# A change to a kernel

A Trainium2 kernel in raw Bass. Each change is traced through the code before it is run; then its result is given, and at the end why.

## The inputs

From the reference program:

~~~python
kernel_name = 'mk_conv_preact_d2_conv_nhwc16_8150a6'
_drawn_inputs = setup_inputs
def setup_inputs(seed: int = 0):
    np.random.seed(seed)
    _w = jnp.asarray
    def _rec_inputs():
        import jax
        import jax.numpy as jnp
        _gk = jax.random.key(seed)
        x = -7.109e-05 + 0.9999 * jax.random.normal(jax.random.fold_in(_gk, 1), (64, 256, 256, 16), jnp.float32)
        return x
    x = _rec_inputs()
    def _L0_conv_setup():
        import jax, jax.numpy as jnp
        import numpy as np
        from jax import lax
        N, H, W, C = (64, 256, 256, 16)
        O, K = (16, 3)
        key = jax.random.key(seed)
        k_in, k_u, k_v, k_w = jax.random.split(key, 4)
        u = jax.random.normal(k_u, (O, K), dtype=jnp.float32) * np.sqrt(2.0 / (O + K)).astype(np.float32)
        v = jax.random.normal(k_v, (O, K), dtype=jnp.float32) * np.sqrt(2.0 / (O + K)).astype(np.float32)
        w = jax.random.normal(k_w, (O, C), dtype=jnp.float32) * np.sqrt(2.0 / (O + C)).astype(np.float32)
        b = jnp.zeros((O,), dtype=jnp.float32)
        inputs = jax.random.normal(k_in, (N, H, W, C), dtype=jnp.float32)
        return {'inputs': inputs, 'u': u, 'v': v, 'w': w, 'b': b}
    _L0_conv_all = _L0_conv_setup()
    _L0_conv_in = {k: v for k, v in _L0_conv_all.items() if k in ('u', 'v', 'w', 'b', )}
    del _L0_conv_all
    def _L1_conv_setup():
        import jax, jax.numpy as jnp
        import numpy as np
        from jax import lax
        N, H, W, C = (64, 256, 256, 16)
        O, K = (16, 3)
        key = jax.random.key(seed)
        k_in, k_u, k_v, k_w = jax.random.split(key, 4)
        u = jax.random.normal(k_u, (O, K), dtype=jnp.float32) * np.sqrt(2.0 / (O + K)).astype(np.float32)
        v = jax.random.normal(k_v, (O, K), dtype=jnp.float32) * np.sqrt(2.0 / (O + K)).astype(np.float32)
        w = jax.random.normal(k_w, (O, C), dtype=jnp.float32) * np.sqrt(2.0 / (O + C)).astype(np.float32)
        b = jnp.zeros((O,), dtype=jnp.float32)
        inputs = jax.random.normal(k_in, (N, H, W, C), dtype=jnp.float32)
        return {'inputs': inputs, 'u': u, 'v': v, 'w': w, 'b': b}
    _L1_conv_all = _L1_conv_setup()
    _L1_conv_in = {k: v for k, v in _L1_conv_all.items() if k in ('u', 'v', 'w', 'b', )}
    del _L1_conv_all
    return {
        "x": x,
        "L0_conv_u": _L0_conv_in["u"],
        "L0_conv_v": _L0_conv_in["v"],
        "L0_conv_w": _L0_conv_in["w"],
        "L0_conv_b": _L0_conv_in["b"],
        "L1_conv_u": _L1_conv_in["u"],
        "L1_conv_v": _L1_conv_in["v"],
        "L1_conv_w": _L1_conv_in["w"],
        "L1_conv_b": _L1_conv_in["b"],
    }
def setup_inputs(seed=0):
    import zlib
    import numpy as np
    out = dict(_drawn_inputs(seed))
    spreads = {'L0_conv_b': (0.0, 0.1), 'L1_conv_b': (0.0, 0.1)}
    factors = {}
    for name, (base, spread) in spreads.items():
        noise = np.random.default_rng([zlib.crc32(name.encode()), seed]).standard_normal(out[name].shape)
        drawn = base * np.exp(spread * noise) if base else spread * noise
        out[name] = jnp.asarray(drawn.astype(out[name].dtype))
    for name, factor in factors.items():
        out[name] = (out[name] * factor).astype(out[name].dtype)
    return out
~~~

## The kernel

This version passes the check below.

~~~python
from contextlib import ExitStack
import numpy as np
import concourse.bass as bass
from concourse import mybir
IMAGES, H, W, C = 64, 256, 256, 16
P = 128
HALVES = H // P
GN_GROUPS = 8
EPS = 1e-5
TAPS = 3
LAYERS = 2
PX = P // C
SPAN = PX + 2
BANK = 512
BUFS = 4
JOBS = BUFS * LAYERS
GROUPS = IMAGES // BUFS
TILES_W = []
_start = 0
while _start < W:
    _windows = [s for s in range(_start, _start + 4 * PX, PX) if s < W]
    _end = _windows[-1] + PX
    TILES_W.append((_start + (_start > 0), W - 1 if _end == W else _end - 2, _windows))
    _start = W if _end == W else _end - 2
TILES = [(half, *t) for half in range(HALVES) for t in TILES_W]
NT = len(TILES)
T_SLOTS = 3
PS_T, PS_Z, PS_B = 2, 2, 3
LOAD_AT = 6
STORE_AT = 3
EARLY = 2
SEAM_AT = 9
STAT_AT, ROOT_AT = 10, 12
BANDS = list(range(C))
BANDS.insert(SEAM_AT, "seam")
NB = len(BANDS)
ADD_PX = 32
ADDS = HALVES * W // ADD_PX
STATS = HALVES * GN_GROUPS
FILL_FROM = 3
FILL_A = 24
PARAMS = C + 2 * TAPS * C + C + TAPS + 1
def on_scalar(i):
    return i % 3 == 2
ZA = sum(on_scalar(i) for i in range(NT))
ZV = NT - ZA
def z_before(i, scalar):
    return sum(on_scalar(n) == scalar for n in range(i + 1))
def layer_of(k):
    return k % 4 // 2
def buf_of(k):
    return 2 * (k // 4) + k % 2
def build(nc, x, params, shifts, spans, seams, pick, out):
    fp32 = mybir.dt.float32
    ALU = mybir.AluOpType
    ACT = mybir.ActivationFunctionType
    AX = mybir.AxisListType
    x_rows = x.rearrange("n (s p) w c -> n p s (w c)", p=P)
    out_rows = out.rearrange("n (s p) w c -> n p s (w c)", p=P)
    with ExitStack() as ctx:
        def sb(name, shape):
            return ctx.enter_context(nc.sbuf_tensor(name, shape, fp32))
        def sem(name):
            return ctx.enter_context(nc.semaphore(name))
        X = [sb(f"image{b}", [P, HALVES, W * C]) for b in range(BUFS)]
        Z = sb("z", [P, C, HALVES, W])
        R = sb("relu", [P, C, HALVES, W])
        T = sb("transposed", [P, T_SLOTS, BANK])
        band = [sb(f"band{y}", [P, C, P]) for y in range(LAYERS)]
        mix = [sb(f"mix{y}", [P, SPAN, C]) for y in range(LAYERS)]
        seam_w = [sb(f"seam_w{y}", [P, P]) for y in range(LAYERS)]
        par = [sb(f"parameters{y}", [P, PARAMS]) for y in range(LAYERS)]
        shift = sb("shift", [P, TAPS, P])
        span = sb("span", [P, TAPS, SPAN])
        pick_s = sb("pick", [P, 2, GN_GROUPS])
        ones = sb("ones", [P, P])
        seam_z = sb("seam_z", [P, W])
        seam_r = sb("seam_r", [2 * C, W])
        bn = sb("bn", [P, STATS, 2, 3])
        squares = sb("squares", [P, STATS, 2])
        sums = sb("sums", [P, 2, GN_GROUPS])
        picked = sb("picked", [P, 2, GN_GROUPS])
        moments = sb("moments", [P, 2])
        small = sb("small", [P, 6])
        norm = sb("norm", [P, 2, 2])
        seam_mask = Z[:, 0:1, :, :].rearrange("p l s w -> p (l s w)")[:, 0:TAPS * P].rearrange(
            "p (i m) -> p i m", i=TAPS)
        z_flat = Z[:, 1:1 + LAYERS, :, :].rearrange("p l s w -> p l (s w)")
        mixed = [z_flat[:, y, 0:TAPS * C].rearrange("p (j l) -> p j l", j=TAPS) for y in range(LAYERS)]
        part = [z_flat[:, y, TAPS * C:(TAPS + SPAN) * C].rearrange("p (q l) -> p q l", q=SPAN)
                for y in range(LAYERS)]
        scratch = [R[:, 4 * y:4 * y + 4, :, :].rearrange("p l s w -> p (l s w)").rearrange(
            "p (l m) -> p l m", l=C) for y in range(LAYERS)]
        ps_t = [ctx.enter_context(nc.psum_tensor(f"ps_t{i}", [P, BANK], fp32)) for i in range(PS_T)]
        ps_z = [ctx.enter_context(nc.psum_tensor(f"ps_z{i}", [P, BANK], fp32)) for i in range(PS_Z)]
        ps_b = [ctx.enter_context(nc.psum_tensor(f"ps_b{i}", [P, BANK], fp32)) for i in range(PS_B)]
        ps_s = ctx.enter_context(nc.psum_tensor("ps_s", [P, BANK], fp32))
        const_in = sem("const_in")
        image_in = [sem(f"image_in{b}") for b in range(BUFS)]
        image_out = [sem(f"image_out{b}") for b in range(BUFS)]
        ones_set = sem("ones_set")
        built = sem("built")
        set_step = sem("set_step")
        set_step_pool = sem("set_step_pool")
        turned = sem("turned")
        normed = sem("normed")
        z_made = sem("z_made")
        z_vector = sem("z_vector")
        z_scalar = sem("z_scalar")
        seam_in = sem("seam_in")
        banded = sem("banded")
        relued = sem("relued")
        seam_out = sem("seam_out")
        added = sem("added")
        stat_step = sem("stat_step")
        stat_sums = sem("stat_sums")
        rooted = sem("rooted")
        norm_set = sem("norm_set")
        def value(per_job, t, k, count):
            return t * (JOBS * per_job) + (k * per_job + count)
        def grouped(eng, group):
            group(0, True, False)
            with eng.Fori(1, GROUPS - 1) as t:
                group(t, False, False)
            group(GROUPS - 1, False, True)
        block = ctx.enter_context(nc.Block())
        def build_matrices(engine, eng, y, steps):
            wt = par[y][:, 0:C]
            u = par[y][:, C:C + TAPS * C].rearrange("p (l j) -> p j l", j=TAPS)
            v = par[y][:, C + TAPS * C:C + 2 * TAPS * C].rearrange("p (l i) -> p i l", i=TAPS)
            seam_v = par[y][:, PARAMS - 1 - TAPS:PARAMS - 1]
            done = [0]
            def step(instruction):
                done[0] += 1
                instruction.then_inc(steps, 1)
                eng.wait_ge(steps, done[0])
            for j in range(TAPS):
                step(engine.tensor_tensor(mixed[y][:, j, :], wt, u[:, j, :], ALU.mult))
            shape = [P, SPAN, C]
            for j in range(TAPS):
                to = mix[y][:, :, :] if j == 0 else part[y]
                step(engine.tensor_tensor(to, span[:, j, :].unsqueeze(2).to_broadcast(shape),
                                          mixed[y][:, j, :].unsqueeze(1).to_broadcast(shape), ALU.mult))
                if j:
                    step(engine.tensor_tensor(mix[y][:], mix[y][:], part[y], ALU.add))
            shape = [P, C, P]
            for i in range(TAPS):
                to = band[y] if i == 0 else scratch[y]
                step(engine.tensor_tensor(to[:, :, :], shift[:, i, :].unsqueeze(1).to_broadcast(shape),
                                          v[:, i, :].unsqueeze(2).to_broadcast(shape), ALU.mult))
                if i:
                    step(engine.tensor_tensor(band[y][:], band[y][:], scratch[y][:, :, :], ALU.add))
            for i in range(TAPS):
                to = seam_w[y] if i == 0 else part[y].rearrange("p q l -> p (q l)")[:, 0:P]
                step(engine.tensor_tensor(to[:, :], seam_mask[:, i, :],
                                          seam_v[:, i:i + 1].to_broadcast([P, P]), ALU.mult))
                if i:
                    step(engine.tensor_tensor(seam_w[y][:], seam_w[y][:], to[:, :], ALU.add))
            engine.tensor_copy(small_done[y], par[y][:, 0:1]).then_inc(built, 1)
        small_done = [small[:, 4 + y:5 + y] for y in range(LAYERS)]
        @block.sync
        def _(sp):
            for y in range(LAYERS):
                sp.dma_start(par[y][:], params[y]).then_inc(const_in, 16)
            sp.dma_start(shift[:], shifts).then_inc(const_in, 16)
            sp.dma_start(span[:], spans).then_inc(const_in, 16)
            sp.dma_start(seam_mask, seams).then_inc(const_in, 16)
            sp.dma_start(pick_s[:], pick).then_inc(const_in, 16)
            for b in range(BUFS):
                sp.dma_start(X[b][:], x_rows[b]).then_inc(image_in[b], 16)
            def group(t, first, last):
                for k in range(JOBS):
                    sp.wait_ge(banded, value(NB, t, k, 1))
                    for s, p in enumerate((P - 2, 0)):
                        sp.dma_start(seam_z[2 * s * C:2 * (s + 1) * C, :],
                                     Z[p:p + 2, :, s, :]).then_inc(seam_in, 16)
                    sp.wait_ge(relued, value(NB, t, k, NB))
                    for r, (p, s) in enumerate(((P - 1, 0), (0, 1))):
                        sp.dma_start(R[p:p + 1, :, s, :], seam_r[r * C:(r + 1) * C, :]).then_inc(seam_out, 16)
            grouped(sp, group)
        @block.gpsimd
        def _(pool):
            nc.gpsimd.memset(ones[:], 1.0).then_inc(ones_set, 1)
            nc.gpsimd.memset(seam_z[:], 0.0).then_inc(ones_set, 1)
            pool.wait_ge(const_in, 16 * 6)
            build_matrices(nc.gpsimd, pool, 1, set_step_pool)
        @block.tensor
        def _(pe):
            def transposes(t, k, i):
                half, _, _, windows = TILES[i]
                b = buf_of(k)
                if layer_of(k) == 0:
                    pe.wait_ge(image_in[b], (t + 1) * 16)
                else:
                    chunks = (windows[-1] + PX - 1) // ADD_PX + 1
                    pe.wait_ge(added, value(ADDS, t, k - 2 + 1 - 1, half * (ADDS // HALVES) + chunks))
                if not (isinstance(t, int) and t == 0 and k == 0 and i < PS_T):
                    pe.wait_ge(normed, value(NT, t, k, i - PS_T + 1))
                for n, s in enumerate(windows):
                    last = nc.tensor.transpose(ps_t[i % PS_T][:, n * P:(n + 1) * P],
                                               X[b][:, half, s * C:(s + PX) * C], shift[:, 1, :])
                last.then_inc(turned, 1)
            def rows_step(t, k, i):
                _, lo, hi, windows = TILES[i]
                pe.wait_ge(normed, value(NT, t, k, i + 1))
                if i >= PS_Z:
                    scalar = on_scalar(i - PS_Z)
                    pe.wait_ge(z_scalar if scalar else z_vector,
                               value(ZA if scalar else ZV, t, k, z_before(i - PS_Z, scalar)))
                for n, s in enumerate(windows):
                    a, z = max(s - 1, lo), min(s + PX, hi)
                    last = nc.tensor.matmul(
                        ps_z[i % PS_Z][:, (a - lo) * C:(z + 1 - lo) * C],
                        T[:, i % T_SLOTS, n * P:(n + 1) * P],
                        mix[layer_of(k)][:, a - s + 1:z - s + 2, :].rearrange("p q l -> p (q l)"),
                        start=(n == 0), stop=(n == len(windows) - 1), skip_group_check=True)
                last.then_inc(z_made, 1)
            def group(t, first, last):
                for k in range(JOBS):
                    y = layer_of(k)
                    for i in range(NT):
                        if i < NT - PS_T:
                            transposes(t, k, i + PS_T)
                        rows_step(t, k, i)
                        if i >= NT - PS_T and k + 1 < JOBS:
                            transposes(t, k + 1, i + PS_T - NT)
                        elif i >= NT - PS_T and not last:
                            transposes(t + 1, 0, i + PS_T - NT)
                    pe.wait_ge(z_vector, value(ZV, t, k, ZV))
                    pe.wait_ge(z_scalar, value(ZA, t, k, ZA))
                    for m, l in enumerate(BANDS):
                        if m >= PS_B:
                            pe.wait_ge(relued, value(NB, t, k, m - PS_B + 1))
                        elif not (first and k == 0):
                            pe.wait_ge(relued, value(NB, t, k, -NB + (NB - 1 - m) // PS_B * PS_B + m + 1))
                        if l == "seam":
                            pe.wait_ge(seam_in, value(2 * 16, t, k, 2 * 16))
                            nc.tensor.matmul(ps_b[m % PS_B][:, 0:W], seam_w[y][:], seam_z[:],
                                             start=True, stop=True).then_inc(banded, 1)
                        else:
                            nc.tensor.matmul(ps_b[m % PS_B][:], band[y][:, l, :],
                                             Z[:, l, :, :].rearrange("p s w -> p (s w)"),
                                             start=True, stop=True).then_inc(banded, 1)
                        if m == STAT_AT and not (last and k == JOBS - 1):
                            stat_product(t, k + 1)
            def stat_product(t, k):
                pe.wait_ge(stat_step, value(STAT_STEPS, t, k, STAT_SUMS))
                nc.tensor.matmul(ps_s[:, 0:2 * GN_GROUPS], ones[:], sums[:].rearrange("p a g -> p (a g)"),
                                 start=True, stop=True).then_inc(stat_sums, 1)
            pe.wait_ge(const_in, 16 * 6)
            pe.wait_ge(ones_set, 2)
            for i in range(PS_T):
                transposes(0, 0, i)
            stat_product(0, 0)
            pe.wait_ge(built, LAYERS)
            grouped(pe, group)
        @block.scalar
        def _(act):
            def root(t, k):
                act.wait_ge(stat_step, value(STAT_STEPS, t, k, STAT_VAR))
                nc.scalar.activation(small[:, 2:3], small[:, 1:2], ACT.Sqrt).then_inc(rooted, 1)
            def normalise(t, k, i, first):
                n = len(TILES[i][3]) * P
                if i == 0:
                    act.wait_ge(norm_set, value(1, t, k, 1))
                act.wait_ge(turned, value(NT, t, k, i + 1))
                if not (first and k == 0 and i < T_SLOTS):
                    act.wait_ge(z_made, value(NT, t, k, i - T_SLOTS + 1))
                nc.scalar.activation(T[:, i % T_SLOTS, 0:n], ps_t[i % PS_T][:, 0:n], ACT.Identity,
                                     scale=norm[:, k % 2, 0:1], bias=norm[:, k % 2, 1:2]).then_inc(normed, 1)
            def store(t, b):
                act.dma_start(out_rows[t * BUFS + b], X[b][:]).then_inc(image_out[b], 16)
            def load(t, b):
                act.wait_ge(image_out[b], (t + 1) * 16)
                act.dma_start(X[b][:], x_rows[(t + 1) * BUFS + b]).then_inc(image_in[b], 16)
            def z_out(t, k, i):
                half, lo, hi, _ = TILES[i]
                act.wait_ge(z_made, value(NT, t, k, i + 1))
                nc.scalar.activation(
                    Z[:, :, half, lo:hi + 1],
                    ps_z[i % PS_Z][:, 0:(hi + 1 - lo) * C].rearrange("p (q l) -> p l q", l=C),
                    ACT.Identity).then_inc(z_scalar, 1)
            def group(t, first, last):
                for k in range(JOBS):
                    y = layer_of(k)
                    for i in range(NT):
                        if i >= EARLY or (first and k == 0):
                            normalise(t, k, i, first)
                        if i >= 2 and on_scalar(i - 2):
                            z_out(t, k, i - 2)
                        if i == LOAD_AT and layer_of(k - 2) == 1 and not (first and k < 2) and not (
                                last and k > 1):
                            load(t - 1 if k < 2 else t, buf_of((k - 2) % JOBS))
                    for i in range(NT - 2, NT):
                        if on_scalar(i):
                            z_out(t, k, i)
                    if not (first and k == 0):
                        act.wait_ge(added, value(ADDS, t, k, 0))
                    for m, l in enumerate(BANDS):
                        act.wait_ge(banded, value(NB, t, k, m + 1))
                        if l == "seam":
                            nc.scalar.activation(seam_r[:], ps_b[m % PS_B][0:2 * C, 0:W], ACT.Relu,
                                                 bias=par[y][0:2 * C, PARAMS - 1:PARAMS]).then_inc(relued, 1)
                        else:
                            at = C + 2 * TAPS * C + l
                            nc.scalar.activation(R[:, l, :, :].rearrange("p s w -> p (s w)"),
                                                 ps_b[m % PS_B][:], ACT.Relu,
                                                 bias=par[y][:, at:at + 1]).then_inc(relued, 1)
                        if m == STORE_AT and layer_of(k - 1) == 1 and not (first and k == 0):
                            store(t - 1 if k == 0 else t, buf_of((k - 1) % JOBS))
                        if m == ROOT_AT and not (last and k == JOBS - 1):
                            root(t, k + 1)
                        if m >= NB - 1 - EARLY and m < NB - 1 and not (last and k == JOBS - 1):
                            normalise(t, k + 1, m - (NB - 1 - EARLY), False)
            act.wait_ge(const_in, 16 * 6)
            root(0, 0)
            grouped(act, group)
            act.wait_ge(added, IMAGES * LAYERS * ADDS)
            store(GROUPS - 1, BUFS - 1)
            for b in range(BUFS):
                act.wait_ge(image_out[b], GROUPS * 16)
        @block.vector
        def _(dve):
            def z_out(t, k, i):
                half, lo, hi, _ = TILES[i]
                dve.wait_ge(z_made, value(NT, t, k, i + 1))
                nc.vector.tensor_copy(
                    Z[:, :, half, lo:hi + 1],
                    ps_z[i % PS_Z][:, 0:(hi + 1 - lo) * C].rearrange("p (q l) -> p l q", l=C),
                ).then_inc(z_vector, 1)
            def add(t, k, c):
                s, w0 = c // (ADDS // HALVES), c % (ADDS // HALVES) * ADD_PX
                if c == 0:
                    dve.wait_ge(seam_out, value(2 * 16, t, k, 2 * 16))
                x_ch = X[buf_of(k % JOBS)][:, s, w0 * C:(w0 + ADD_PX) * C].rearrange("p (w c) -> p c w", c=C)
                nc.vector.tensor_tensor(x_ch, x_ch, R[:, :, s, w0:w0 + ADD_PX], ALU.add).then_inc(added, 1)
            def stat(t, k, n):
                if n == 0:
                    if layer_of(k) == 0:
                        dve.wait_ge(image_in[buf_of(k % JOBS)], (t + k // JOBS + 1) * 16)
                    else:
                        dve.wait_ge(added, value(ADDS, t, k - 1, 0))
                g, s = n % GN_GROUPS, n // GN_GROUPS
                pair = X[buf_of(k % JOBS)][:, s, :].rearrange("p (w c) -> p w c", c=C)[:, :, 2 * g:2 * g + 2]
                return nc.vector.bn_stats(bn[:, n, :, :].rearrange("p a b -> p (a b)"), pair)
            def norm_of(t, k, last_stat):
                done = [0]
                def step(instruction):
                    done[0] += 1
                    instruction.then_inc(stat_step, 1)
                    dve.wait_ge(stat_step, value(STAT_STEPS, t, k, done[0]))
                per = float(P * HALVES * W * 2 // (P * HALVES * 2))
                means, m2s = bn[:, :, :, 1], bn[:, :, :, 2]
                step(last_stat)
                step(nc.vector.tensor_tensor(squares[:], means, means, ALU.mult))
                step(nc.vector.scalar_tensor_tensor(out=squares[:], in0=squares[:], scalar=per, in1=m2s,
                                                    op0=ALU.mult, op1=ALU.add))
                step(nc.vector.tensor_reduce(sums[:, 0, :], bn[:, :, :, 1].rearrange(
                    "p (s g) a -> p g s a", s=HALVES), AX.XY, ALU.add))
                step(nc.vector.tensor_reduce(sums[:, 1, :], squares[:].rearrange(
                    "p (s g) a -> p g s a", s=HALVES), AX.XY, ALU.add))
                assert done[0] == STAT_SUMS
                dve.wait_ge(stat_sums, value(1, t, k, 1))
                step(nc.vector.tensor_tensor(picked[:].rearrange("p a g -> p (a g)"), ps_s[:, 0:2 * GN_GROUPS],
                                             pick_s[:].rearrange("p a g -> p (a g)"), ALU.mult))
                step(nc.vector.tensor_reduce(moments[:], picked[:], AX.X, ALU.add))
                mean, square = moments[:, 0:1], moments[:, 1:2]
                step(nc.vector.tensor_tensor(small[:, 0:1], mean, mean, ALU.mult))
                step(nc.vector.tensor_scalar(small[:, 3:4], square, small[:, 0:1], EPS,
                                             ALU.subtract, ALU.add))
                step(nc.vector.reciprocal(small[:, 1:2], small[:, 3:4]))
                assert done[0] == STAT_VAR
                dve.wait_ge(rooted, value(1, t, k, 1))
                scale, bias = norm[:, k % 2, 0:1], norm[:, k % 2, 1:2]
                step(nc.vector.tensor_scalar(small[:, 0:1], small[:, 2:3], small[:, 2:3], small[:, 3:4],
                                             ALU.mult, ALU.mult))
                step(nc.vector.tensor_scalar(small[:, 0:1], small[:, 0:1], -0.5, 1.5, ALU.mult, ALU.add))
                step(nc.vector.tensor_tensor(scale, small[:, 0:1], small[:, 2:3], ALU.mult))
                nc.vector.tensor_scalar(bias, mean, scale, -1.0, ALU.mult, ALU.mult).then_inc(norm_set, 1)
                assert done[0] == STAT_STEPS
            def group(t, first, last):
                for k in range(JOBS):
                    fill = []
                    if not (first and k == 0):
                        fill += [("add", c) for c in range(ADDS)]
                    if not (last and k == JOBS - 1):
                        fill += [("stat", n) for n in range(STATS)]
                    early = min(FILL_A, len(fill) - 1)
                    def do(count):
                        for what, n in fill[:count]:
                            if what == "add":
                                add(t, k - 1, n)
                            else:
                                ins = stat(t, k + 1, n)
                                if n == STATS - 1:
                                    norm_of(t, k + 1, ins)
                        del fill[:count]
                    for i in range(NT):
                        if not on_scalar(i):
                            z_out(t, k, i)
                        if i >= FILL_FROM:
                            do(early * (i + 1 - FILL_FROM) // (NT - FILL_FROM)
                               - early * (i - FILL_FROM) // (NT - FILL_FROM))
                    do(len(fill))
            dve.wait_ge(const_in, 16 * 6)
            for n in range(STATS):
                ins = stat(0, 0, n)
            norm_of(0, 0, ins)
            build_matrices(nc.vector, dve, 0, set_step)
            grouped(dve, group)
            for c in range(ADDS):
                add(GROUPS - 1, JOBS - 1, c)
STAT_SUMS, STAT_VAR, STAT_STEPS = 5, 10, 13
def constants():
    row, col = np.arange(P)[:, None], np.arange(P)[None, :]
    shifts = np.stack([row == col + i - 1 for i in range(TAPS)], 1).astype(np.float32)
    px, slot = np.arange(P)[:, None] // C, np.arange(SPAN)[None, :]
    spans = np.stack([px - slot + 2 == j for j in range(TAPS)], 1).astype(np.float32)
    same = (row % C == col % C) & (row < 4 * C) & (col < 2 * C)
    seams = np.stack([same & (row // C - col // C == i) for i in range(TAPS)], 1).astype(np.float32)
    group = (np.arange(P) % C // (C // GN_GROUPS))[:, None] == np.arange(GN_GROUPS)[None, :]
    pick = np.stack([group / (P * HALVES * 2), group / (P * HALVES * 2 * W)], 1).astype(np.float32)
    return {"shifts": shifts, "spans": spans, "seams": seams, "pick": pick}
def layer_params(u, v, w, b):
    def row(a):
        return np.tile(a.reshape(1, -1), (P, 1))
    return np.concatenate([np.tile(w.T, (PX, 1)), row(u), row(v), row(b),
                           np.tile(v, (P // C, 1)), np.tile(b[:, None], (P // C, 1))], axis=1)
def kernel(x, L0_conv_u, L0_conv_v, L0_conv_w, L0_conv_b, L1_conv_u, L1_conv_v, L1_conv_w, L1_conv_b):
    import concourse.bacc as bacc
    from concourse.bass_utils import run_bass_kernel_spmd
    layers = [[np.asarray(a) for a in q] for q in (
        (L0_conv_u, L0_conv_v, L0_conv_w, L0_conv_b), (L1_conv_u, L1_conv_v, L1_conv_w, L1_conv_b))]
    arrays = {"x": np.ascontiguousarray(x),
              "params": np.ascontiguousarray(np.stack([layer_params(*q) for q in layers])), **constants()}
    nc = bacc.Bacc("TRN2", target_bir_lowering=False, num_devices=1, dynamic_dma_scratch_size=1024)
    aps = {n: nc.dram_tensor("in_" + n, a.shape, mybir.dt.from_np(a.dtype), kind="ExternalInput").ap()
           for n, a in arrays.items()}
    out = nc.dram_tensor("out", (IMAGES, H, W, C), mybir.dt.float32, kind="ExternalOutput").ap()
    build(nc, aps["x"], aps["params"], aps["shifts"], aps["spans"], aps["seams"], aps["pick"], out)
    result = run_bass_kernel_spmd(nc, [{"in_" + n: a for n, a in arrays.items()}], core_ids=[0])
    return result.results[0]["out"]
~~~

## The check

Each version is built for the chip and then run in the instruction-level simulator with its race detector on. The run must end, and the outputs must be finite and agree with the reference within bounds. A version can fail by a data race, a semaphore race, a deadlock, NaN or inf, wrong values, a read of memory that it has not written, or a refusal by the build. The simulator fills memory that was never written with NaN and refuses most reads of bytes that still belong to an earlier tile.

## Change 1, to the kernel above

~~~diff
--- before.py
+++ after.py
@@ -40,6 +40,8 @@
 FILL_FROM = 3
 FILL_A = 24
 PARAMS = C + 2 * TAPS * C + C + TAPS + 1
+SEAM_PARTS = 4
+SEAM_W = W // SEAM_PARTS
 def on_scalar(i):
     return i % 3 == 2
 ZA = sum(on_scalar(i) for i in range(NT))
@@ -75,7 +77,7 @@
         pick_s = sb("pick", [P, 2, GN_GROUPS])
         ones = sb("ones", [P, P])
         seam_z = sb("seam_z", [P, W])
-        seam_r = sb("seam_r", [2 * C, W])
+        seam_r = sb("seam_r", [SEAM_PARTS * 2 * C, SEAM_W])
         bn = sb("bn", [P, STATS, 2, 3])
         squares = sb("squares", [P, STATS, 2])
         sums = sb("sums", [P, 2, GN_GROUPS])
@@ -119,10 +121,8 @@
         def value(per_job, t, k, count):
             return t * (JOBS * per_job) + (k * per_job + count)
         def grouped(eng, group):
-            group(0, True, False)
-            with eng.Fori(1, GROUPS - 1) as t:
-                group(t, False, False)
-            group(GROUPS - 1, False, True)
+            for t in range(GROUPS):
+                group(t, t == 0, t == GROUPS - 1)
         block = ctx.enter_context(nc.Block())
         def build_matrices(engine, eng, y, steps):
             wt = par[y][:, 0:C]
@@ -176,7 +176,9 @@
                                      Z[p:p + 2, :, s, :]).then_inc(seam_in, 16)
                     sp.wait_ge(relued, value(NB, t, k, NB))
                     for r, (p, s) in enumerate(((P - 1, 0), (0, 1))):
-                        sp.dma_start(R[p:p + 1, :, s, :], seam_r[r * C:(r + 1) * C, :]).then_inc(seam_out, 16)
+                        for q in range(SEAM_PARTS):
+                            sp.dma_start(R[p:p + 1, :, s, q * SEAM_W:(q + 1) * SEAM_W],
+                                         seam_r[(2 * q + r) * C:(2 * q + r + 1) * C, :]).then_inc(seam_out, 16)
             grouped(sp, group)
         @block.gpsimd
         def _(pool):
@@ -235,8 +237,12 @@
                             pe.wait_ge(relued, value(NB, t, k, -NB + (NB - 1 - m) // PS_B * PS_B + m + 1))
                         if l == "seam":
                             pe.wait_ge(seam_in, value(2 * 16, t, k, 2 * 16))
-                            nc.tensor.matmul(ps_b[m % PS_B][:, 0:W], seam_w[y][:], seam_z[:],
-                                             start=True, stop=True).then_inc(banded, 1)
+                            for q in range(SEAM_PARTS):
+                                last = nc.tensor.matmul(ps_b[m % PS_B][2 * C * q:2 * C * (q + 1), 0:SEAM_W],
+                                                        seam_w[y][0:4 * C, 0:2 * C],
+                                                        seam_z[0:4 * C, q * SEAM_W:(q + 1) * SEAM_W],
+                                                        start=True, stop=True)
+                            last.then_inc(banded, 1)
                         else:
                             nc.tensor.matmul(ps_b[m % PS_B][:], band[y][:, l, :],
                                              Z[:, l, :, :].rearrange("p s w -> p (s w)"),
@@ -299,8 +305,8 @@
                     for m, l in enumerate(BANDS):
                         act.wait_ge(banded, value(NB, t, k, m + 1))
                         if l == "seam":
-                            nc.scalar.activation(seam_r[:], ps_b[m % PS_B][0:2 * C, 0:W], ACT.Relu,
-                                                 bias=par[y][0:2 * C, PARAMS - 1:PARAMS]).then_inc(relued, 1)
+                            nc.scalar.activation(seam_r[:], ps_b[m % PS_B][0:SEAM_PARTS * 2 * C, 0:SEAM_W], ACT.Relu,
+                                                 bias=par[y][0:SEAM_PARTS * 2 * C, PARAMS - 1:PARAMS]).then_inc(relued, 1)
                         else:
                             at = C + 2 * TAPS * C + l
                             nc.scalar.activation(R[:, l, :, :].rearrange("p s w -> p (s w)"),
@@ -331,7 +337,7 @@
             def add(t, k, c):
                 s, w0 = c // (ADDS // HALVES), c % (ADDS // HALVES) * ADD_PX
                 if c == 0:
-                    dve.wait_ge(seam_out, value(2 * 16, t, k, 2 * 16))
+                    dve.wait_ge(seam_out, value(2 * SEAM_PARTS * 16, t, k, 2 * SEAM_PARTS * 16))
                 x_ch = X[buf_of(k % JOBS)][:, s, w0 * C:(w0 + ADD_PX) * C].rearrange("p (w c) -> p c w", c=C)
                 nc.vector.tensor_tensor(x_ch, x_ch, R[:, :, s, w0:w0 + ADD_PX], ALU.add).then_inc(added, 1)
             def stat(t, k, n):
~~~

### Trace

1. The hunks, in order.
- New constants `SEAM_PARTS = 4`, `SEAM_W = 64`.
- `seam_r` goes from [32, 256] to [128, 64].
- `grouped` becomes a Python loop over 16 groups instead of first group, `Fori`, last group. This affects every engine that calls it.
- SP: two DMAs from `seam_r` to `R` become eight, each incrementing `seam_out` by 16.
- PE, `group`: one seam matmul into a `ps_b` bank becomes four, at partitions 32q and columns 0:64; the result is kept in a name `last`, and `banded` is incremented once.
- ACT: the seam Relu covers 128 partitions by 64 columns, with bias rows 0:128.
- DVE: the `seam_out` wait in `add` goes from 32 to 128 per job.

2. Sizes. `TILES_W` starts at 0, 30, ..., 240, which is 9 tiles, so NT = 18. NB = 17, JOBS = 8, ADDS = 16. `seam_r` falls from 1024 to 256 bytes per partition, so space shrinks.

3. Seam layout. Is row 32q + 16r + c of `seam_r` what the DMAs expect? The matmul for part q uses `seam_w[y][0:4 * C, 0:2 * C]`, which is 64 rows by 32 columns. The mask `(row < 4 * C) & (col < 2 * C)` leaves nothing nonzero outside that block, so K = 64 loses nothing. Its output row m = 16r + c lands at partition 32q + m for pixels 64q to 64q + 63. The DMA reads `(2 * q + r) * C`, which is 32q + 16r. For q = 3, r = 1 that is rows 112:128, written to pixels 192:256. The layout agrees.

4. Bias. `par[y][0:128, PARAMS - 1:PARAMS]` is the column built by `np.tile(b[:, None], (P // C, 1))`, so row 32q + 16r + c holds b[c]. All 128 rows are loaded.

5. PSUM. The seam is m = 9, bank 0. The wait `relued` to m - 3 + 1 = 7 covers the read of m = 6, the bank's previous user. The four outputs occupy quadrants 0 to 3. The Trainium skill's PSUM page says that `first_mm` clears per bank and quadrant, so no part disturbs another. All four have operands starting at SBUF partition 0, so only the column tile differs, and the TensorE page names 0/32/64/96 as tile positions. That page also says that matmuls complete in program order, so one increment on the fourth covers all four. Whether this builder accepts a tile at 96 without an explicit position is not shown.

6. `seam_out`. Each job issues 2 × 4 DMAs of 16, which is 128, matching the new wait. Job 0 waits for 128, job 7 of group 0 for 1024, the final job for 16384. Could increments of job k+1 help meet the wait of job k? SP issues them after `relued` of job k+1 is full, ACT starts those Relus after `added` for job k is full, and those adds come after the wait. That order closes it. The Trainium skill does not give a maximum semaphore value.

7. `seam_r` reuse. ACT waits `added` of the previous job before its bands, and those adds waited for all eight DMAs. The overwrite is ordered.

8. The unrolled `grouped`. With t an int, `value` gives plain numbers. `first` is true only for t = 0, and `last` is meant to be true only for t = 15. `transposes` skips its `normed` wait only for t = 0, k = 0, i < 2, as intended. The call `group(t, t == 0, t == GROUPS - 1)` passes what the three old calls passed.

9. The name `last` in the PE hunk. The new line is `last = nc.tensor.matmul(ps_b[...]...)`, and it stands directly inside `def group(t, first, last)`. Is it the parameter of that function? Yes: `transposes` and `rows_step` use a `last` of their own, but this loop is in the body of `group`. From m = 9 of job k = 0 onward, `last` holds an instruction object, which is truthy by ordinary Python rules, for the rest of that call.

10. Where that is read later in the call.
- `if m == STAT_AT and not (last and k == JOBS - 1)`: STAT_AT = 10 comes after the seam at 9. For k = 0 to 6 the second term is false, so `stat_product(t, k + 1)` is emitted. For k = 7 the condition is false in every group, not only the final one, so `stat_product(0, 8)` is not emitted.
- `elif i >= NT - PS_T and not last`: at k = 7, i = 16 and 17, `transposes(t + 1, 0, 0)` and `transposes(t + 1, 0, 1)` are not emitted either.

11. Consequence at group 0, job 7. `stat_sums` gets 1 from the prologue `stat_product(0, 0)` and 7 from k = 0 to 6, so it is 8. DVE's `last` is its own parameter, False in group 0, so its fill includes the statistics for job 8 and calls `norm_of(0, 8, ins)`. That waits for `stat_sums` at `value(1, 0, 8, 1)` = 9. No instruction before PE's next `stat_product`, in group 1 at k = 0, can supply it. The question is whether PE can get there.

12. ACT at job 7, m = 12, calls `root(0, 8)`, which waits `stat_step` at 13 × 8 + 10 = 114. DVE has made only 5 steps of that set, 109, before its stop. ACT's increments of `relued` in this job therefore end at 13 (m = 0 to 12).

13. PE at job 7 goes on through m = 15, which needs `relued` 13 in the job. At m = 16 it needs 16 - 3 + 1 = 14, which ACT never reaches. PE waits on ACT, ACT on DVE, DVE on PE. SP waits for `relued` 17 of the same job. Nothing can move.

14. Were the cycle escaped, group 1's `turned` would still lack two increments per group, so the pipeline would also be misaligned. This is later and secondary.

15. Ranking. The data layout, bias, bank use and `seam_out` counts hold. The shadowed parameter drops a matmul and two transposes at job 7 of group 0 on every schedule, and the closed wait of steps 11 to 13 follows with certainty. The only thing that could come sooner is a builder objection to the output at partition 96, which no printed line supports. The forecast is a deadlock.

Verdict before the run: it deadlocks (chance of passing: 3 in 100).

### Result

The version deadlocked.

~~~text
DeadlockException: Deadlock detected!
simulate(): machine quiescent with 17 timeline(s) still parked — deadlock:
  Core 0: PE waits for ACT, ACT waits for DVE, DVE waits for PE.
  Core 0: PE is stuck at I-3623 (Matmult, kernel.py:247): relued (Sem120) is 132 and must be >= 133. ACT I-34007 (Activation, kernel.py:312) would add 1, but comes 1 instruction after I-3
~~~

## Trying a fix

Steps 9 to 13 found this fault. PE's line gives `relued` 132 where 133 is needed: 7 × 17 + 13 against 7 × 17 + 14, job 7 at m = 16. The ACT line is cut. The repair gives the seam matmul its own name, sparing `group`'s `last`.

~~~diff
--- before.py
+++ after.py
@@ -239,9 +239,9 @@
                             pe.wait_ge(seam_in, value(2 * 16, t, k, 2 * 16))
                             for q in range(SEAM_PARTS):
-                                last = nc.tensor.matmul(ps_b[m % PS_B][2 * C * q:2 * C * (q + 1), 0:SEAM_W],
-                                                        seam_w[y][0:4 * C, 0:2 * C],
-                                                        seam_z[0:4 * C, q * SEAM_W:(q + 1) * SEAM_W],
-                                                        start=True, stop=True)
-                            last.then_inc(banded, 1)
+                                seam_mm = nc.tensor.matmul(ps_b[m % PS_B][2 * C * q:2 * C * (q + 1), 0:SEAM_W],
+                                                           seam_w[y][0:4 * C, 0:2 * C],
+                                                           seam_z[0:4 * C, q * SEAM_W:(q + 1) * SEAM_W],
+                                                           start=True, stop=True)
+                            seam_mm.then_inc(banded, 1)
                         else:
                             nc.tensor.matmul(ps_b[m % PS_B][:], band[y][:, l, :],
~~~

With `last` left as the Boolean parameter, PE emits `stat_product(t, 8)` and both transposes for the next group at job 7, so `stat_sums` reaches 9 and the cycle opens. No count or space changes. A second fault could still show in later groups, in the four column tiles or in `seam_out` rising to 16384. The layout and waits hold on paper, so a pass is likely. Chance of passing: 90 in 100.

The patched version passed the check.

The run confirms that the rename removes the deadlock and that the four column tiles and the higher `seam_out` counts pass the check; the patched version was not run on a chip. The patch cures the fault, since the dropped matmul and transposes are emitted again. It gives up nothing of the change and adds no wait. Renaming the parameter of PE's `group` and its two later reads would serve as well.

## Why change 1 failed

The rule is Python scoping, visible in the code: an assignment to a parameter's name rebinds it for the rest of the call. Before the change, `group` stored no matmul, and `transposes` and `rows_step` kept `last` in their own scopes. A chip would hang too: the waits are in the program, and the debugging page of the Trainium skill lists unsatisfiable semaphore waits as a cause of hangs (not run).

The trace in hindsight. The forecast of a deadlock was right, and steps 9 to 13 decided it. The doubt in step 5, whether the builder accepts an output at partition 96, is settled for the build and simulator by the patched version, which keeps those four matmuls. The secondary loss in step 14, two `turned` increments for the next group, comes from the same rebinding and is absent from the patched version.

To carry over. When a change assigns to a name inside a function that emits an engine's stream, check whether the name is already a parameter or variable that the same call reads afterwards, also on a later turn of a loop in lines above the assignment, and recount the instructions and semaphore increments that depend on those reads.
